# A change to a kernel

A Trainium2 kernel in raw Bass. Each change is traced through the code before it is run; then its result is given, and at the end why.

## The kernel

This version passes the check below. Parts that the changes do not touch are left out, as marked.

~~~python
from contextlib import ExitStack
import numpy as np
# ... lines 3 to 8 stand in the diff
AX = mybir.AxisListType
P = 128
LN_EPS = 1e-5
LEAKY = 0.01
FP4_BLOCK = 16
FP4_MAX = 6.0
FP4_TINY = 1e-12
GATE_FLOOR = 0.25
# ... lines 17 to 22 stand in the diff
    DEPTH = wq.shape[0]
    HEADS = 8
    DH = D // HEADS
    HID = w1.shape[2]
    HC = HID // P
    T = SEQ // P
    W = T * D
    HALF = W // 2
    TH = T // 2
    PIECES = 2 * HC
    ITEMS = DEPTH * B
# ... lines 34 to 44 left out
    ctx = ExitStack()
    with ctx:
        def sb(name, width, parts=P):
            return ctx.enter_context(nc.sbuf_tensor(name, [parts, width], F32))
        def sem(name):
            return ctx.enter_context(nc.semaphore(name))
        def after(eng, semaphore, value):
            if not (isinstance(value, int) and value <= 0):
                eng.wait_ge(semaphore, value)
        x_in = sb("x_in", B * W)
# ... lines 55 to 61 stand in the diff
        identity = sb("identity", P)
# ... lines 63 to 77 stand in the diff
        bn1, bn2, bn0 = sb("bn1", T * 6), sb("bn2", T * 6), sb("bn0", T * 6)
        mean1, mean2, mean0, row_total, row_gap, row_square = (sb(n, T) for n in ("mean1", "mean2", "mean0", "row_total", "row_gap", "row_square"))
        ve1, ve2, ve0, rstd1, rstd2, rstd0 = (sb(n, T) for n in ("ve1", "ve2", "ve0", "rstd1", "rstd2", "rstd0"))
# ... lines 81 to 98 stand in the diff
        f_turn_bank = [S1[:, n * HALF:n * HALF + IC * P] for n in range(2)]
        f_gate_bank = [ring[0][:, 0:INNER], mlp[0][:, 0:INNER]]
        f_up_bank = [ring[1][:, 0:INNER], mlp[1][:, 0:INNER]]
        def tile(buf, t):
            return buf[:, t * D:(t + 1) * D]
        def layer_col(kind, layer):
            return ln_cols[:, bass.ds(kind * DEPTH + layer, 1)]
        LN1W, LN1B, LN2W, LN2B = range(4)
        x_loaded = [sem(f"x_loaded{b}") for b in range(2)]
# ... lines 108 to 115 stand in the diff
        ln_turned, ln_ready = sem("ln_turned"), sem("ln_ready")
# ... lines 117 to 124 stand in the diff
        x_ready = sem("x_ready")
        bn1_done, mean1_steps, ve1_ready, rstd1_ready, norm1_ready = (
            sem(n) for n in ("bn1_done", "mean1_steps", "ve1_ready", "rstd1_ready", "norm1_ready"))
        t1_done, norm1_t_ready, k_done, q_done = (sem(n) for n in ("t1_done", "norm1_t_ready", "k_done", "q_done"))
        k_max_ready, k_exp_t_ready, k_turned, k_exp_ready, k_rec_ready = (
            sem(n) for n in ("k_max_ready", "k_exp_t_ready", "k_turned", "k_exp_ready", "k_rec_ready"))
        q_max_ready, q_shifted, q_exp_ready, q_sum_ready, q_rec_ready, q_prob_ready, q_turned, q_prob_t_ready = (
            sem(n) for n in ("q_max_ready", "q_shifted", "q_exp_ready", "q_sum_ready", "q_rec_ready",
                             "q_prob_ready", "q_turned", "q_prob_t_ready"))
        z_done, z_n_ready, z_turned, z_t_ready, ctx_done, ctx_t_ready, ctx_o_done, ctx_o_ready = (
# ... lines 135 to 144 stand in the diff
        f_gated, f_x1_ready, f_bn_done, f_mean_steps, f_ve_ready, f_rstd_ready, f_centred, f_h_ready = (
            sem(n) for n in ("f_gated", "f_x1_ready", "f_bn_done", "f_mean_steps", "f_ve_ready", "f_rstd_ready",
# ... lines 147 to 160 left out
        def _(sp):
            sp.dma_start(cond_s[:, 0:D], cond).then_inc(cond_loaded, 16)
            sp.dma_start(wmod_s, wmod).then_inc(wmod_loaded, 16)
            for n, rows in enumerate((ln1_w, ln1_b, ln2_w, ln2_b)):
# ... lines 165 to 175 stand in the diff
                sp.dma_start(x_in[:, b * W:(b + 1) * W], x_rows[b]).then_inc(x_rest_loaded, 16)
            def load_layer(l):
                after(sp, k_done, l * B)
                sp.dma_start(wk_s[:, :], wk[bass.ds(l, 1)].rearrange("l f o -> f (l o)")).then_inc(wk_ready, 16)
                after(sp, q_done, l * B)
                sp.dma_start(wq_s[:, :], wq[bass.ds(l, 1)].rearrange("l f o -> f (l o)")).then_inc(wq_ready, 16)
                after(sp, ctx_done, l * B)
# ... lines 183 to 190 stand in the diff
            load_layer(0)
            with sp.Fori(1, DEPTH) as l:
                load_layer(l)
            sp.wait_ge(attn_done, ITEMS)
# ... lines 195 to 199 left out
            sp.dma_start(f_w[:, 2 * IC * D:WCOLS], w_down).then_inc(f_w_loaded, 16)
            with sp.Fori(0, B) as b:
                sp.wait_ge(f_out_ready, 2 * b + 2)
                sp.dma_start(out_rows[bass.ds(b, 1)].rearrange("b p k -> p (b k)"),
# ... lines 204 to 220 stand in the diff
            emit(2, hid=True, quant=True)
            with engine.Fori(3, UNITS - 1) as v:
# ... lines 223 to 228 left out
        def _(pe):
# ... lines 230 to 237 left out
            for b in range(B):
                o = pair[b * 2 * D // W]
                c = b * 2 * D % W
# ... lines 241 to 298 stand in the diff
                    for t in range(T):
                        last = nc.tensor.transpose(tile(S0, t), tile(norm1, t), identity[:, :])
# ... lines 301 to 303 left out
                if attention:
# ... lines 305 to 311 left out
                    pe.wait_ge(wq_ready, 16 * (i // B + 1))
# ... lines 313 to 332 stand in the diff
                        last = nc.tensor.matmul(S1[:, 0:D], tile(k_exp, t), tile(norm1, t),
# ... lines 334 to 360 stand in the diff
                    pe.wait_ge(ctx_o_ready, i + 1)
                    pe.wait_ge(q_prob_t_ready, i + 1)
# ... lines 363 to 368 stand in the diff
            for n in range(2):
# ... lines 370 to 421 left out
        def _(act):
            act.wait_ge(cond_loaded, 16)
            act.activation(cond_s[:, D:2 * D], cond_s[:, 0:D], ACT.Exp, scale=-1.0).then_inc(cond_exp, 1)
# ... lines 425 to 442 stand in the diff
                    if t == 0:
                        act.wait_ge(rstd2_ready, j + 1)
                        after(act, t2_done, j)
                    last = act.activation(tile(norm2, t), x_all[:, bass.ds((j % B) * W + t * D, D)], ACT.Identity,
# ... lines 447 to 495 stand in the diff
            for n in range(2):
                act.activation(f_wt[:, n * INNER:(n + 1) * INNER], pair[n][:, 0:INNER], ACT.Copy).then_inc(f_w_ready, 1)
            act.activation(f_wt[:, 2 * INNER:2 * INNER + (IC - 1) * D], ring[0][:, 0:(IC - 1) * D], ACT.Copy).then_inc(f_w_ready, 1)
# ... lines 499 to 523 left out
        def _(dve):
# ... lines 525 to 537 left out
            def row_stats(src, bn, mean_out, ve, tiles, bn_done, mean_steps, ve_ready, n):
# ... lines 539 to 543 left out
                part = bn[:, 0:6 * tiles].rearrange("p (t k) -> p k t", k=6)
# ... lines 545 to 563 left out
            def front_apply(b):
                for t in range(T):
                    last = nc.vector.scalar_tensor_tensor(
                        out=x_all[:, bass.ds(b * W + t * D, D)], in0=x_in[:, bass.ds(b * W + t * D, D)],
                        scalar=mean0[:, t:t + 1], in1=mod_in[:, bass.ds(b * 2 * D + D, D)],
                        op0=ALU.subtract, op1=ALU.mult)
                last.then_inc(centred0, 1)
                dve.wait_ge(centred0, b + 1)
                dve.wait_ge(rstd0_ready, b + 1)
                for t in range(T):
                    last = nc.vector.scalar_tensor_tensor(
                        out=x_all[:, bass.ds(b * W + t * D, D)], in0=x_all[:, bass.ds(b * W + t * D, D)],
                        scalar=rstd0[:, t:t + 1], in1=mod_in[:, bass.ds(b * 2 * D, D)], op0=ALU.mult, op1=ALU.add)
                    if t % TH == TH - 1:
                        last.then_inc(front_ready, 1)
# ... lines 579 to 587 left out
            def normalise1(j):
                dve.wait_ge(rstd1_ready, j + 1)
                after(dve, z_done, j)
                for t in range(T):
# ... lines 592 to 606 stand in the diff
                    nc.vector.tensor_reduce(k_neg_max, S1[:, :], AX.X, ALU.max, negate=True).then_inc(k_max_ready, 1)
                    dve.wait_ge(q_done, i + 1)
                    nc.vector.tensor_reduce(q_max[:, :], heads(S0[:, :]), AX.X, ALU.max).then_inc(q_max_ready, 1)
                    dve.wait_ge(q_max_ready, i + 1)
                    after(dve, q_exp_ready, i)
# ... lines 612 to 617 stand in the diff
                    dve.wait_ge(k_exp_t_ready, i + 1)
                    nc.vector.reciprocal(k_rec, k_sum).then_inc(k_rec_ready, 1)
                    dve.wait_ge(q_exp_ready, i + 1)
                    nc.vector.tensor_reduce(q_sum[:, :], heads(q_exp), AX.X, ALU.add).then_inc(q_sum_ready, 1)
                    dve.wait_ge(q_sum_ready, i + 1)
                    after(dve, q_prob_ready, i)
# ... lines 624 to 653 stand in the diff
                    dve.wait_ge(ln_ready, 1)
# ... lines 655 to 664 left out
            front_apply(0)
            stats1(0, True)
# ... lines 667 to 687 stand in the diff
            def spread(ap, n):
                return ap.unsqueeze(2).to_broadcast((P, n, FP4_BLOCK))
            def block_scales(src, top, scale, inv, steps, at):
                nc.vector.tensor_reduce(top[:, :], blocks(src), AX.X, ALU.max, apply_absolute_value=True).then_inc(steps, 1)
# ... lines 692 to 764 left out
        def _(pool):
# ... lines 766 to 777 left out
            def root(rstd, ve, tiles, ve_count, rstd_ready):
                return pool.tensor_tensor(rstd[:, 0:tiles], ve[:, 0:tiles], minus_half[:, 0:tiles], ALU.pow).then_inc(rstd_ready, 1)
            def front_root(b):
                pool.wait_ge(ve0_ready, b + 1)
                after(pool, front_ready, 2 * b)
                root(rstd0, ve0, T, b + 1, rstd0_ready)
            def root1(j):
# ... lines 785 to 798 stand in the diff
                    pool.wait_ge(q_rec_ready, i + 1)
                    after(pool, q_turned, i)
                    pool.tensor_tensor(q_prob.rearrange("p (g d) -> p g d", d=DH), q_exp.rearrange("p (g d) -> p g d", d=DH),
                                       q_rec[:, :].unsqueeze(2).to_broadcast((P, GROUPS, DH)), ALU.mult).then_inc(q_prob_ready, 1)
                if front:
                    front_root(i + 2)
            front_root(0)
# ... lines 806 to 812 stand in the diff
                pool.memset(f_w[REST:P, c:c + D], 0.0).then_inc(f_w_padded, 1)
# ... lines 814 to 876 left out
~~~

## The check

Each version is built for the chip and then run in the instruction-level simulator with its race detector on. The run must end, and the outputs must be finite and agree with the reference within bounds. A version can fail by a data race, a semaphore race, a deadlock, NaN or inf, wrong values, a read of memory that it has not written, or a refusal by the build. The simulator fills memory that was never written with NaN and refuses most reads of bytes that still belong to an earlier tile. The race detector takes semaphore waits and drains, with what follows from them, as order. Queue order serves between TensorE's matmuls and transposes, except in the row-tile case below; on another engine it does not order a compute instruction's write after an earlier compute instruction's read, whatever the distance. It also counts as data races, when nothing orders them, two engines on one PSUM bank and 32-partition quadrant, reads included; two matmuls from different row tiles of one tiling mode into one bank and quadrant; and two Pool instructions in which different Q7 cores both read or both write the same 16 partitions, the cores being counted from each operand's start partition. A wait on an engine's compute instruction covers its earlier compute instructions. Most reads of SBUF or PSUM bytes last written under another tensor's name are refused, padding included.

## Change 1, to the kernel above

~~~diff
--- before.py
+++ after.py
@@ -3,6 +3,7 @@
 import concourse.bass as bass
 from concourse import mybir
 F32 = mybir.dt.float32
+F16 = mybir.dt.float16
 I32 = mybir.dt.int32
 ALU = mybir.AluOpType
 ACT = mybir.ActivationFunctionType
@@ -17,6 +18,8 @@
 EXPONENT_BITS = 0x7F800000
 ROUND_MAGIC = 1.5 * 2.0 ** 22
 TIES_DOWN = 1.0 - 2.0 ** -24
+ROW_SIZE, WEIGHT_SIZE = 2.0 ** 11, 2.0 ** 12
+BOUND_FLOOR = 2.0 ** -60
 def adaln_block(nc, x, ln1_w, ln1_b, wq, wk, wv, wo, bo, ln2_w, ln2_b, w1, w2,
                 w_gate, w_up, w_down, cond, wmod, out):
     B, SEQ, D = x.shape
@@ -55,7 +58,14 @@
         x_all = sb("x_all", B * W)
         mod_in = sb("mod_in", B * 2 * D)
         mod_out = sb("mod_out", B * 4 * D)
-        linear = sb("linear", DEPTH * D)
+        w1_halves = sb("w1_halves", DEPTH * HID)
+        w1_hi = w1_halves[:, 0:DEPTH * HID // 2].bitcast(F16)
+        w1_lo = w1_halves[:, DEPTH * HID // 2:DEPTH * HID].bitcast(F16)
+        bounds = sb("bounds", 2 * DEPTH)
+        row_bounds = sb("row_bounds", P, 2 * DEPTH)
+        down_rows = sb("down_rows", 2 * P, 2 * DEPTH)
+        downs = sb("downs", 2 * DEPTH)
+        ups = sb("ups", 3 * DEPTH)
         bo_rows = sb("bo_rows", DEPTH * D)
         ln_rows = sb("ln_rows", D, 4 * DEPTH)
         ln_cols = sb("ln_cols", 4 * DEPTH)
@@ -63,15 +73,16 @@
         head_mask = sb("head_mask", D)
         minus_half = sb("minus_half", T)
         wk_s, wq_s, wv_s, wo_s = (sb(n, D) for n in ("wk_s", "wq_s", "wv_s", "wo_s"))
-        w1_s, w2_s = sb("w1_s", HID), sb("w2_s", HC * D)
-        arena = sb("arena", 10 * W)
-        stage = arena[:, 0:DEPTH * 2 * HID]
+        w2_s = sb("w2_s", HC * D)
+        arena = sb("arena", 11 * W)
         (k_exp_t, k_exp, q_shift, q_exp, q_prob, q_prob_t,
-         norm1, norm1_t, norm2, norm2_t) = (arena[:, n * W:(n + 1) * W] for n in range(10))
+         norm1, norm1_t, norm2, norm2_t, norm2_halves) = (arena[:, n * W:(n + 1) * W] for n in range(11))
+        norm2_hi, norm2_lo = norm2_halves[:, 0:HALF].bitcast(F16), norm2_halves[:, HALF:W].bitcast(F16)
         hidden_t = sb("hidden_t", HC * W)
+        stage = hidden_t[:, 0:DEPTH * HID]
+        cond_b = hidden_t[:, DEPTH * HID:DEPTH * HID + W]
         small = sb("small", 4 * D)
         z_n, z_t, ctx_t, ctx_o = (small[:, n * D:(n + 1) * D] for n in range(4))
-        w1_t = sb("w1_t", 2 * HID)
         cols = sb("cols", 4)
         k_neg_max, k_sum, k_rec = (cols[:, n:n + 1] for n in range(3))
         q_max, q_sum, q_rec = (sb(n, GROUPS) for n in ("q_max", "q_sum", "q_rec"))
@@ -81,18 +92,18 @@
         nmean2, nmr2 = sb("nmean2", T), sb("nmr2", T)
         cond_s = sb("cond_s", 5 * D, B)
         wmod_s = norm2_t[:, 0:6 * D]
-        cond_b = norm1_t
         f_act, f_up, f_hid, f_hid_n, f_hid_m, f_hid_q = (arena[:, n * UH:(n + 1) * UH] for n in range(6))
         f_hid_q_t = arena[:, 6 * UH:6 * UH + IC * HALF]
         f_h, f_x_n, f_x_m, f_x_q = (mod_in[:, n * HALF:(n + 1) * HALF] for n in range(4))
-        f_x_q_t, f_out = w1_t[:, 0:HALF], w1_t[:, HALF:2 * HALF]
+        f_x_q_t, f_out = w1_halves[:, 0:HALF], w1_halves[:, HALF:2 * HALF]
         f_w, f_w_n, f_w_m, f_w_q = (arena[:, n * WCOLS:(n + 1) * WCOLS] for n in range(4))
         f_wt = hidden_t[:, 0:2 * INNER + IC * D]
         f_x_max, f_x_scale, f_x_inv = (sb(n, TH * XB) for n in ("f_x_max", "f_x_scale", "f_x_inv"))
         f_h_max, f_h_scale, f_h_inv = (sb(n, TH * IB) for n in ("f_h_max", "f_h_scale", "f_h_inv"))
         f_w_max, f_w_scale, f_w_inv = (sb(n, WCOLS // FP4_BLOCK) for n in ("f_w_max", "f_w_scale", "f_w_inv"))
         pair = [ctx.enter_context(nc.psum_tensor(f"pair{n}", [P, W], F32)) for n in range(2)]
-        ring = [ctx.enter_context(nc.psum_tensor(f"ring{n}", [P, HALF], F32)) for n in range(2)]
+        ring_pair = ctx.enter_context(nc.psum_tensor("ring_pair", [P, W], F32))
+        ring = [ring_pair[:, n * HALF:(n + 1) * HALF] for n in range(2)]
         mlp = [ctx.enter_context(nc.psum_tensor(f"mlp{n}", [P, HALF], F32)) for n in range(2)]
         S0, S1 = pair
         f_x_bank, f_down_bank = S0[:, 0:HALF], S0[:, HALF:W]
@@ -108,8 +119,8 @@
         x_rest_loaded = sem("x_rest_loaded")
         cond_loaded, wmod_loaded, ln_loaded, bo_loaded, stage_loaded = (
             sem(n) for n in ("cond_loaded", "wmod_loaded", "ln_loaded", "bo_loaded", "stage_loaded"))
-        wk_ready, wq_ready, wv_ready, wo_ready, w1_ready, w2_ready = (
-            sem(n + "_ready") for n in ("wk", "wq", "wv", "wo", "w1", "w2"))
+        wk_ready, wq_ready, wv_ready, wo_ready, w2_ready = (
+            sem(n + "_ready") for n in ("wk", "wq", "wv", "wo", "w2"))
         const_steps, identity_ready, mask_ready = (sem(n) for n in ("const_steps", "identity_ready", "mask_ready"))
         cond_exp, cond_steps, cond_silu, cond_turned, cond_ready = (
             sem(n) for n in ("cond_exp", "cond_steps", "cond_silu", "cond_turned", "cond_ready"))
@@ -117,8 +128,9 @@
         mod_in_done, mod_in_copied, mod_in_ready = (sem(n) for n in ("mod_in_done", "mod_in_copied", "mod_in_ready"))
         mod_out_done, mod_out_copied, mod_out_steps = (
             sem(n) for n in ("mod_out_done", "mod_out_copied", "mod_out_steps"))
-        w1_turned, w1_t_ready, linear_done, linear_ready = (
-            sem(n) for n in ("w1_turned", "w1_t_ready", "linear_done", "linear_ready"))
+        bound_steps, bounds_ready, bounds_turned, downs_ready, downs_done, scales_ready, w1_hi_ready, w1_ready = (
+            sem(n) for n in ("bound_steps", "bounds_ready", "bounds_turned", "downs_ready", "downs_done", "scales_ready",
+                             "w1_hi_ready", "w1_ready"))
         bn0_done, mean0_steps, ve0_ready, rstd0_ready, centred0 = (
             sem(n) for n in ("bn0_done", "mean0_steps", "ve0_ready", "rstd0_ready", "centred0"))
         front_ready = sem("front_ready")
@@ -135,10 +147,11 @@
             sem(n) for n in ("z_done", "z_n_ready", "z_turned", "z_t_ready", "ctx_done", "ctx_t_ready",
                              "ctx_o_done", "ctx_o_ready"))
         attn_done, x_mid_ready = sem("attn_done"), sem("x_mid_ready")
-        bn2_done, mean2_steps, ve2_ready, pow2_done, rstd2_ready, norm2_ready, t2_done, norm2_t_ready = (
+        bn2_done, mean2_steps, ve2_ready, pow2_done, rstd2_ready, norm2_ready, t2_done, norm2_hi_ready, norm2_t_ready, norm2_lo_ready = (
             sem(n) for n in ("bn2_done", "mean2_steps", "ve2_ready", "pow2_done", "rstd2_ready", "norm2_ready",
-                             "t2_done", "norm2_t_ready"))
-        hidden_done, hidden_ready = sem("hidden_done"), sem("hidden_ready")
+                             "t2_done", "norm2_hi_ready", "norm2_t_ready", "norm2_lo_ready"))
+        hidden_done, hidden_copied = sem("hidden_done"), sem("hidden_copied")
+        hidden_ready = sem("hidden_ready")
         mlp_done = sem("mlp_done")
         f_w_loaded, f_w_padded, f_w_steps, f_w_turned, f_w_ready = (
             sem(n) for n in ("f_w_loaded", "f_w_padded", "f_w_steps", "f_w_turned", "f_w_ready"))
@@ -165,11 +178,7 @@
                 sp.dma_start(ln_rows[n * DEPTH:(n + 1) * DEPTH, :], rows).then_inc(ln_loaded, 16)
             for b in range(2):
                 sp.dma_start(x_in[:, b * W:(b + 1) * W], x_rows[b]).then_inc(x_loaded[b], 16)
-            st = stage[:, :].rearrange("p (l k) -> p l k", l=DEPTH)
-            sp.dma_start(st[:, :, 0:HID], w1.rearrange("l f h -> f l h")).then_inc(stage_loaded, 16)
-            for l in range(DEPTH):
-                sp.dma_start(st[:, l, HID:2 * HID].rearrange("p (c o) -> p c o", c=HC),
-                             w2[l].rearrange("(c p) o -> p c o", p=P)).then_inc(stage_loaded, 16)
+            sp.dma_start(stage.rearrange("p (l k) -> p l k", l=DEPTH), w1.rearrange("l f h -> f l h")).then_inc(stage_loaded, 16)
             bo_src = bo.rearrange("l o -> (l o)").rearrange("(a k) -> a k", a=1)
             sp.dma_start(bo_rows[:, :], bo_src.to_broadcast((P, DEPTH * D))).then_inc(bo_loaded, 16)
             for b in range(2, B):
@@ -183,8 +192,6 @@
                 sp.dma_start(wv_s[:, :], wv[bass.ds(l, 1)].rearrange("l f o -> f (l o)")).then_inc(wv_ready, 16)
                 after(sp, ctx_o_done, l * B)
                 sp.dma_start(wo_s[:, :], wo[bass.ds(l, 1)].rearrange("l f o -> f (l o)")).then_inc(wo_ready, 16)
-                after(sp, hidden_done, l * B * PIECES)
-                sp.dma_start(w1_s[:, :], w1[bass.ds(l, 1)].rearrange("l f o -> f (l o)")).then_inc(w1_ready, 16)
                 after(sp, mlp_done, l * B * 2)
                 sp.dma_start(w2_s[:, :].rearrange("p (c o) -> p c o", c=HC),
                              w2[bass.ds(l, 1)].rearrange("l (c p) o -> p (l c) o", p=P)).then_inc(w2_ready, 16)
@@ -204,17 +211,19 @@
                              x_all[:, bass.ds(b * W, W)]).then_inc(f_stored, 16)
             sp.wait_ge(f_stored, 16 * B)
         def phases(emit, engine):
-            emit(0, front=True)
-            emit(1, first=True, front=True)
-            emit(2, first=True, second=True, front=True)
-            with engine.Fori(3, B - 2) as i:
-                emit(i, first=True, second=True, front=True)
-            emit(B - 2, first=True, second=True, layer0=True)
+            emit(0, front=True, prepare=True)
+            emit(1, norm=True, front=True)
+            emit(2, norm=True, first=True, front=True)
+            emit(3, norm=True, first=True, second=True, front=True)
+            with engine.Fori(4, B - 2) as i:
+                emit(i, norm=True, first=True, second=True, front=True)
+            emit(B - 2, norm=True, first=True, second=True, layer0=True)
             with engine.Fori(B - 1, ITEMS - 1) as i:
-                emit(i, first=True, second=True)
-            emit(ITEMS - 1, first=True, second=True, ahead=False)
-            emit(ITEMS, attention=False, first=True, second=True, ahead=False)
-            emit(ITEMS + 1, attention=False, second=True, ahead=False)
+                emit(i, norm=True, first=True, second=True)
+            emit(ITEMS - 1, norm=True, first=True, second=True, ahead=False)
+            emit(ITEMS, attention=False, norm=True, first=True, second=True, ahead=False)
+            emit(ITEMS + 1, attention=False, first=True, second=True, ahead=False)
+            emit(ITEMS + 2, attention=False, second=True, ahead=False)
         def ffn_phases(emit, engine):
             emit(0)
             emit(1, hid=True)
@@ -241,58 +250,49 @@
                 last = nc.tensor.matmul(o[:, c:c + 2 * D], tile(cond_b, b), wmod_s[:, 0:2 * D], start=True, stop=True)
                 if b % (B // 2) == B // 2 - 1:
                     last.then_inc(mod_in_done, 1)
-            for b in range(B):
-                after(pe, mod_out_copied, b - 1)
-                nc.tensor.matmul(ring[b % 2][:, :], tile(cond_b, b), wmod_s[:, 2 * D:6 * D],
-                                 start=True, stop=True).then_inc(mod_out_done, 1)
-            pe.wait_ge(stage_loaded, 16 * (DEPTH + 1))
             pe.wait_ge(mod_in_copied, 2)
-            for l in range(DEPTH + 1):
-                if l < DEPTH:
-                    after(pe, w1_t_ready, l - 1)
-                    for c in range(HC):
-                        last = nc.tensor.transpose(pair[l % 2][:, c * P:(c + 1) * P],
-                                                   stage[:, l * 2 * HID + c * P:l * 2 * HID + (c + 1) * P], identity[:, :])
-                    last.then_inc(w1_turned, 1)
-                if l >= 1:
-                    m = l - 1
-                    pe.wait_ge(w1_t_ready, m + 1)
-                    if m < 2:
-                        pe.wait_ge((cond_ready, ln_ready)[m], 1)
-                    after(pe, linear_ready, m - 1)
-                    for c in range(HC):
-                        last = nc.tensor.matmul(mlp[m % 2][:, 0:D], w1_t[:, (m % 2) * HID + c * P:(m % 2) * HID + (c + 1) * P],
-                                                stage[:, m * 2 * HID + HID + c * D:m * 2 * HID + HID + (c + 1) * D],
-                                                start=(c == 0), stop=(c == HC - 1))
-                    last.then_inc(linear_done, 1)
-            pe.wait_ge(linear_ready, DEPTH)
-            pe.wait_ge(mod_out_copied, B)
+            def prepare_mod_out(batches):
+                for b in batches:
+                    after(pe, mod_out_copied, b - 1)
+                    nc.tensor.matmul(ring[b % 2], tile(cond_b, b), wmod_s[:, 2 * D:6 * D],
+                                     start=True, stop=True).then_inc(mod_out_done, 1)
+            def prepare_scales():
+                pe.wait_ge(bounds_ready, 1)
+                nc.tensor.transpose(mlp[0][0:2 * DEPTH, 0:P], bounds[:, :], identity[:, :]).then_inc(bounds_turned, 1)
+                pe.wait_ge(downs_ready, 1)
+                nc.tensor.matmul(mlp[1][:, 0:2 * DEPTH], down_rows[:, P:2 * P], identity[0:2 * DEPTH, 0:2 * DEPTH],
+                                 start=True, stop=True).then_inc(downs_done, 1)
             def second_mlp(j, tiles):
                 for t in tiles:
                     h = t // TH
                     o = mlp[h][:, (t % TH) * D:(t % TH + 1) * D]
                     if t % TH == 0:
-                        pe.wait_ge(hidden_ready, PIECES * j + HC * (h + 1))
+                        pe.wait_ge(hidden_ready, 2 * j + h + 1)
                         if t == 0:
                             pe.wait_ge(w2_ready, 16 * (j // B + 1))
                         after(pe, x_ready, 2 * (j - 1) + h + 1)
-                    nc.tensor.matmul(o, tile(norm2_t, t), linear[:, bass.ds((j // B) * D, D)], start=True, stop=False)
                     for c in range(HC):
                         last = nc.tensor.matmul(o, hidden_t[:, c * W + t * D:c * W + (t + 1) * D],
-                                                w2_s[:, c * D:(c + 1) * D], start=False, stop=(c == HC - 1))
+                                                w2_s[:, c * D:(c + 1) * D], start=(c == 0), stop=(c == HC - 1))
                     if t % TH == TH - 1:
                         last.then_inc(mlp_done, 1)
             def first_mlp(j, pieces):
                 for n in pieces:
                     h, c = n // HC, n % HC
+                    hi = w1_hi[:, bass.ds((j // B) * HID + c * P, P)]
+                    lo = w1_lo[:, bass.ds((j // B) * HID + c * P, P)]
+                    rows_hi, rows_lo = (a[:, h * HALF:(h + 1) * HALF] for a in (norm2_hi, norm2_lo))
+                    pe.wait_ge(w1_ready, DEPTH)
                     if n == 0:
                         pe.wait_ge(norm2_t_ready, j + 1)
-                        pe.wait_ge(w1_ready, 16 * (j // B + 1))
-                    after(pe, hidden_ready, PIECES * j + n - 1)
-                    nc.tensor.matmul(ring[n % 2][:, :], w1_s[:, c * P:(c + 1) * P],
-                                     norm2_t[:, h * HALF:(h + 1) * HALF], start=True, stop=True).then_inc(hidden_done, 1)
-            def emit(i, attention=True, first=False, second=False, ahead=True, front=False, layer0=False):
-                j, k = i - 1, i - 2
+                    after(pe, hidden_copied, PIECES * j + n - 1)
+                    nc.tensor.matmul(ring[n % 2], hi, rows_hi, start=True, stop=False)
+                    nc.tensor.matmul(ring[n % 2], lo, rows_hi, start=False, stop=False)
+                    pe.wait_ge(w1_ready, DEPTH)
+                    pe.wait_ge(norm2_lo_ready, j + 1)
+                    nc.tensor.matmul(ring[n % 2], hi, rows_lo, start=False, stop=True).then_inc(hidden_done, 1)
+            def emit(i, attention=True, norm=False, first=False, second=False, ahead=True, front=False, layer0=False, prepare=False):
+                m, j, k = i - 1, i - 2, i - 3
                 if attention:
                     pe.wait_ge(norm1_ready, i + 1)
                     after(pe, q_prob_t_ready, i)
@@ -313,20 +313,21 @@
                     for t in range(T):
                         last = nc.tensor.matmul(tile(S0, t), tile(norm1_t, t), wq_s[:, :], start=True, stop=True)
                     last.then_inc(q_done, 1)
+                if prepare:
+                    prepare_mod_out(range(0, B // 2))
                 if second:
-                    second_mlp(k, range(2, T))
+                    second_mlp(k, range(2, 4))
                 if attention:
                     pe.wait_ge(k_exp_t_ready, i + 1)
                     for t in range(T):
                         last = nc.tensor.transpose(tile(S1, t), tile(k_exp_t, t), identity[:, :])
                     last.then_inc(k_turned, 1)
                 if first:
-                    pe.wait_ge(norm2_ready, j + 1)
-                    if attention:
-                        pe.wait_ge(q_shifted, i + 1)
-                    for t in range(T):
-                        last = nc.tensor.transpose(tile(S0, t), tile(norm2, t), identity[:, :])
-                    last.then_inc(t2_done, 1)
+                    first_mlp(j, range(0, 1))
+                if second:
+                    second_mlp(k, range(4, 5))
+                if prepare:
+                    prepare_mod_out(range(B // 2, B))
                 if attention:
                     pe.wait_ge(k_exp_ready, i + 1)
                     for t in range(T):
@@ -334,27 +335,37 @@
                                                 start=(t == 0), stop=(t == T - 1))
                     last.then_inc(z_done, 1)
                 if first:
-                    first_mlp(j, range(0, 2))
+                    first_mlp(j, range(1, 2))
+                if second:
+                    second_mlp(k, range(5, 6))
                 if attention:
                     pe.wait_ge(z_n_ready, i + 1)
                     nc.tensor.transpose(S1[:, HALF:HALF + D], z_n, identity[:, :]).then_inc(z_turned, 1)
                 if first:
-                    first_mlp(j, range(2, 4))
+                    first_mlp(j, range(2, 3))
+                if second:
+                    second_mlp(k, range(6, 7))
                 if attention:
                     pe.wait_ge(z_t_ready, i + 1)
                     pe.wait_ge(wv_ready, 16 * (i // B + 1))
                     nc.tensor.matmul(S1[:, 0:D], wv_s[:, :], z_t, start=True, stop=True).then_inc(ctx_done, 1)
+                if first:
+                    first_mlp(j, range(3, 4))
+                if second:
+                    second_mlp(k, range(7, 8))
+                if attention:
+                    pe.wait_ge(ctx_t_ready, i + 1)
+                    pe.wait_ge(wo_ready, 16 * (i // B + 1))
+                    nc.tensor.matmul(S1[:, HALF:HALF + D], ctx_t, wo_s[:, :], start=True, stop=True).then_inc(ctx_o_done, 1)
+                if prepare:
+                    prepare_scales()
+                if first:
+                    first_mlp(j, range(4, 6))
+                if attention:
                     pe.wait_ge(q_prob_ready, i + 1)
-                    after(pe, norm2_t_ready, i)
                     for t in range(T):
                         last = nc.tensor.transpose(tile(S0, t), tile(q_prob, t), identity[:, :])
                     last.then_inc(q_turned, 1)
-                if first:
-                    first_mlp(j, range(4, 6))
-                if attention:
-                    pe.wait_ge(ctx_t_ready, i + 1)
-                    pe.wait_ge(wo_ready, 16 * (i // B + 1))
-                    nc.tensor.matmul(S1[:, HALF:HALF + D], ctx_t, wo_s[:, :], start=True, stop=True).then_inc(ctx_o_done, 1)
                 if first:
                     first_mlp(j, range(6, PIECES))
                 if attention:
@@ -363,6 +374,15 @@
                     for t in range(T):
                         last = nc.tensor.matmul(tile(S1, t), tile(q_prob_t, t), ctx_o, start=True, stop=True)
                     last.then_inc(attn_done, 1)
+                if norm:
+                    pe.wait_ge(norm2_ready, m + 1)
+                    if isinstance(m, int) and m == 0:
+                        pe.wait_ge(mod_out_copied, B)
+                    else:
+                        after(pe, hidden_copied, PIECES * m)
+                    for t in range(T):
+                        last = nc.tensor.transpose(tile(ring_pair, t), tile(norm2, t), identity[:, :])
+                    last.then_inc(t2_done, 1)
             phases(emit, pe)
             pe.wait_ge(f_w_steps, W_STEPS)
             pe.wait_ge(x_ready, 2 * ITEMS)
@@ -425,18 +445,6 @@
             for n in range(2):
                 act.wait_ge(mod_in_done, n + 1)
                 act.activation(mod_in[:, n * W:(n + 1) * W], pair[n][:, :], ACT.Copy).then_inc(mod_in_copied, 1)
-            for b in range(B):
-                act.wait_ge(mod_out_done, b + 1)
-                act.activation(mod_out[:, b * 4 * D:(b + 1) * 4 * D], ring[b % 2][:, :], ACT.Copy).then_inc(mod_out_copied, 1)
-            for l in range(DEPTH + 1):
-                if l < DEPTH:
-                    act.wait_ge(w1_turned, l + 1)
-                    after(act, linear_done, l - 1)
-                    act.activation(w1_t[:, (l % 2) * HID:(l % 2 + 1) * HID], pair[l % 2][:, 0:HID],
-                                   ACT.Copy).then_inc(w1_t_ready, 1)
-                if l >= 1:
-                    act.wait_ge(linear_done, l)
-                    act.activation(tile(linear, l - 1), mlp[(l - 1) % 2][:, 0:D], ACT.Copy, scale=LEAKY).then_inc(linear_ready, 1)
             act.wait_ge(ln_ready, 1)
             def normalise2(j, tiles):
                 for t in tiles:
@@ -447,49 +455,74 @@
                                           scale=rstd2[:, t:t + 1], bias=nmr2[:, t:t + 1])
                     if t == T - 1:
                         last.then_inc(norm2_ready, 1)
-            def relu(j, pieces):
+            def copy_hidden(j, pieces):
                 for n in pieces:
                     h, c = n // HC, n % HC
                     act.wait_ge(hidden_done, PIECES * j + n + 1)
-                    if n == 0:
-                        after(act, mlp_done, 2 * j)
-                    act.activation(hidden_t[:, c * W + h * HALF:c * W + (h + 1) * HALF], ring[n % 2][:, :], ACT.Relu,
-                                   scale=1.0 - LEAKY).then_inc(hidden_ready, 1)
-            def emit(i, attention=True, first=False, second=False, ahead=True, front=False, layer0=False):
-                j = i - 1
+                    if c == 0:
+                        after(act, mlp_done, 2 * (j - 1) + h + 1)
+                    act.activation(hidden_t[:, c * W + h * HALF:c * W + (h + 1) * HALF], ring[n % 2],
+                                   ACT.Copy).then_inc(hidden_copied, 1)
+            def prepare_mod_out(batches):
+                for b in batches:
+                    act.wait_ge(mod_out_done, b + 1)
+                    act.activation(mod_out[:, b * 4 * D:(b + 1) * 4 * D], ring[b % 2], ACT.Copy).then_inc(mod_out_copied, 1)
+            def prepare_w1():
+                act.wait_ge(scales_ready, 1)
+                for l in range(DEPTH):
+                    act.activation(w1_hi[:, l * HID:(l + 1) * HID], stage[:, l * HID:(l + 1) * HID], ACT.Copy,
+                                   scale=downs[:, DEPTH + l:DEPTH + l + 1]).then_inc(w1_hi_ready, 1)
+            def emit(i, attention=True, norm=False, first=False, second=False, ahead=True, front=False, layer0=False, prepare=False):
+                m, j = i - 1, i - 2
                 if attention:
                     act.wait_ge(t1_done, i + 1)
                     after(act, q_done, i)
                     act.activation(norm1_t, S0[:, :], ACT.Identity, scale=layer_col(LN1W, i // B),
                                    bias=layer_col(LN1B, i // B)).then_inc(norm1_t_ready, 1)
+                if first:
+                    act.wait_ge(t2_done, j + 1)
+                    if isinstance(j, int) and j == 0:
+                        act.wait_ge(scales_ready, 1)
+                    after(act, hidden_done, PIECES * j)
+                    act.activation(norm2_hi, ring_pair[:, :], ACT.Identity, scale=layer_col(LN2W, j // B),
+                                   bias=layer_col(LN2B, j // B)).then_inc(norm2_hi_ready, 1)
+                    act.wait_ge(scales_ready, 1)
+                    after(act, norm2_lo_ready, j)
+                    act.activation(norm2_t, ring_pair[:, :], ACT.Identity, scale=layer_col(LN2W, j // B),
+                                   bias=layer_col(LN2B, j // B)).then_inc(norm2_t_ready, 1)
+                if attention:
                     act.wait_ge(k_max_ready, i + 1)
                     after(act, k_turned, i)
                     after(act, k_rec_ready, i)
                     act.activation(k_exp_t, S1[:, :], ACT.Exp, bias=k_neg_max, accum_out=k_sum).then_inc(k_exp_t_ready, 1)
-                if first:
-                    normalise2(j, range(TH))
-                if attention:
+                if norm:
+                    normalise2(m, range(0, 4))
+                if first:
+                    copy_hidden(j, range(0, 1))
+                if prepare:
+                    prepare_mod_out(range(0, B // 2))
+                if attention:
+                    act.wait_ge(k_turned, i + 1)
+                    after(act, z_done, i)
+                    act.activation(k_exp, S1[:, :], ACT.Copy).then_inc(k_exp_ready, 1)
                     act.wait_ge(q_shifted, i + 1)
                     after(act, q_prob_ready, i)
                     act.activation(q_exp, q_shift, ACT.Exp).then_inc(q_exp_ready, 1)
                 if first:
-                    normalise2(j, range(TH, T))
-                if attention:
-                    act.wait_ge(k_turned, i + 1)
-                    after(act, z_done, i)
-                    act.activation(k_exp, S1[:, :], ACT.Copy).then_inc(k_exp_ready, 1)
-                if first:
-                    act.wait_ge(t2_done, j + 1)
-                    after(act, mlp_done, 2 * j)
-                    act.activation(norm2_t, S0[:, :], ACT.Identity, scale=layer_col(LN2W, j // B),
-                                   bias=layer_col(LN2B, j // B)).then_inc(norm2_t_ready, 1)
-                    relu(j, range(0, 4))
+                    copy_hidden(j, range(1, 2))
+                if norm:
+                    normalise2(m, range(4, T))
+                if first:
+                    copy_hidden(j, range(2, 6))
+                if prepare:
+                    prepare_mod_out(range(B // 2, B))
+                    prepare_w1()
                 if attention:
                     act.wait_ge(q_turned, i + 1)
                     after(act, attn_done, i)
                     act.activation(q_prob_t, S0[:, :], ACT.Copy).then_inc(q_prob_t_ready, 1)
                 if first:
-                    relu(j, range(4, PIECES))
+                    copy_hidden(j, range(6, PIECES))
             phases(emit, act)
             act.wait_ge(f_w_turned, 3)
             act.wait_ge(mlp_done, 2 * ITEMS)
@@ -592,15 +625,89 @@
                     last = nc.vector.tensor_scalar(tile(norm1, t), x_all[:, bass.ds((j % B) * W + t * D, D)],
                                                    mean1[:, t:t + 1], rstd1[:, t:t + 1], ALU.subtract, ALU.mult)
                 last.then_inc(norm1_ready, 1)
-            def add_mlp(j):
-                for h in range(2):
-                    dve.wait_ge(mlp_done, 2 * j + h + 1)
-                    xh = x_all[:, bass.ds((j % B) * W + h * HALF, HALF)]
-                    nc.vector.tensor_tensor(xh, mlp[h][:, :], xh, ALU.add).then_inc(x_ready, 1)
+            def add_mlp(j, h):
+                dve.wait_ge(mlp_done, 2 * j + h + 1)
+                xh = x_all[:, bass.ds((j % B) * W + h * HALF, HALF)]
+                nc.vector.scalar_tensor_tensor(out=xh, in0=mlp[h][:, :], scalar=ups[:, bass.ds(2 * DEPTH + j // B, 1)], in1=xh,
+                                               op0=ALU.mult, op1=ALU.add).then_inc(x_ready, 1)
+            def leaky(j, h):
+                dve.wait_ge(hidden_copied, PIECES * j + HC * (h + 1))
+                part = hidden_t[:, :].rearrange("p (c k) -> p c k", k=W)[:, :, h * HALF:(h + 1) * HALF]
+                nc.vector.scalar_tensor_tensor(out=part, in0=part, scalar=LEAKY, in1=part, op0=ALU.mult,
+                                               op1=ALU.max).then_inc(hidden_ready, 1)
             def heads(ap):
                 return ap.rearrange("p (g d) -> p g d", d=DH)
-            def emit(i, attention=True, first=False, second=False, ahead=True, front=False, layer0=False):
-                k = i - 2
+            def prepare_gates():
+                dve.wait_ge(mod_out_copied, B)
+                mo = mod_out[:, :].rearrange("p (b k) -> p b k", b=B)
+                nc.vector.tensor_scalar(mo[:, :, 2 * D:3 * D], mo[:, :, 2 * D:3 * D], 1.0, None, ALU.add).then_inc(mod_out_steps, 1)
+                for n, g in enumerate((mo[:, :, 0:D], mo[:, :, 3 * D:4 * D])):
+                    size = norm2.rearrange("p (b k) -> p b k", b=B)
+                    sign = norm2_halves.rearrange("p (b k) -> p b k", b=B)
+                    nc.vector.tensor_scalar(size, g, -1.0, GATE_FLOOR, ALU.mult, ALU.max).then_inc(mod_out_steps, 1)
+                    nc.vector.tensor_scalar(sign, g, 0.0, 2.0, ALU.is_ge, ALU.mult).then_inc(mod_out_steps, 1)
+                    dve.wait_ge(mod_out_steps, 4 * n + 3)
+                    nc.vector.tensor_tensor(size, size, g, ALU.max).then_inc(mod_out_steps, 1)
+                    dve.wait_ge(mod_out_steps, 4 * n + 4)
+                    nc.vector.scalar_tensor_tensor(out=g, in0=sign, scalar=-1.0, in1=size, op0=ALU.add,
+                                                   op1=ALU.mult).then_inc(mod_out_steps, 1)
+                    dve.wait_ge(mod_out_steps, 4 * n + 5)
+            def prepare_bounds():
+                w, b = (ln_cols[:, n * DEPTH:(n + 1) * DEPTH] for n in (LN2W, LN2B))
+                sizes = ups[:, 0:2 * DEPTH]
+                nc.vector.tensor_scalar(sizes, ln_cols[:, LN2W * DEPTH:(LN2B + 1) * DEPTH], -1.0, None, ALU.mult).then_inc(bound_steps, 1)
+                dve.wait_ge(stage_loaded, 16)
+                nc.vector.tensor_reduce(bounds[:, DEPTH:2 * DEPTH], stage.rearrange("p (l k) -> p l k", l=DEPTH), AX.X, ALU.max,
+                                        apply_absolute_value=True).then_inc(bound_steps, 1)
+                dve.wait_ge(bound_steps, 1)
+                nc.vector.tensor_tensor(sizes, sizes, ln_cols[:, LN2W * DEPTH:(LN2B + 1) * DEPTH], ALU.max).then_inc(bound_steps, 1)
+                dve.wait_ge(bound_steps, 3)
+                nc.vector.scalar_tensor_tensor(out=bounds[:, 0:DEPTH], in0=sizes[:, 0:DEPTH], scalar=1.01 * D ** 0.5,
+                                               in1=sizes[:, DEPTH:2 * DEPTH], op0=ALU.mult, op1=ALU.add).then_inc(bounds_ready, 1)
+            def power_of_two(ap):
+                return nc.vector.tensor_scalar(ap.bitcast(I32), ap.bitcast(I32), EXPONENT_BITS, None, ALU.bitwise_and)
+            def prepare_downs():
+                top = row_bounds[:, 0:1]
+                dve.wait_ge(bounds_turned, 1)
+                nc.vector.tensor_reduce(top, mlp[0][0:2 * DEPTH, 0:P], AX.X, ALU.max).then_inc(bound_steps, 1)
+                dve.wait_ge(bound_steps, 4)
+                nc.vector.tensor_scalar(top, top, BOUND_FLOOR, None, ALU.max).then_inc(bound_steps, 1)
+                dve.wait_ge(bound_steps, 5)
+                nc.vector.tensor_copy(down_rows[:, 0:P], top.to_broadcast((2 * DEPTH, P))).then_inc(bound_steps, 1)
+                dve.wait_ge(bound_steps, 6)
+                nc.vector.reciprocal(down_rows[:, P:2 * P], down_rows[:, 0:P]).then_inc(bound_steps, 1)
+                dve.wait_ge(bound_steps, 7)
+                power_of_two(down_rows[:, P:2 * P]).then_inc(downs_ready, 1)
+            def prepare_scales():
+                dve.wait_ge(downs_done, 1)
+                nc.vector.tensor_copy(downs[:, :], mlp[1][:, 0:2 * DEPTH]).then_inc(bound_steps, 1)
+                dve.wait_ge(bound_steps, 8)
+                nc.vector.reciprocal(ups[:, 0:2 * DEPTH], downs[:, :]).then_inc(bound_steps, 1)
+                dve.wait_ge(bound_steps, 9)
+                nc.vector.tensor_scalar(ups[:, 0:2 * DEPTH], ups[:, 0:2 * DEPTH], 1.5, None, ALU.mult).then_inc(bound_steps, 1)
+                dve.wait_ge(bound_steps, 10)
+                power_of_two(ups[:, 0:2 * DEPTH]).then_inc(bound_steps, 1)
+                dve.wait_ge(bound_steps, 11)
+                nc.vector.scalar_tensor_tensor(out=ups[:, 2 * DEPTH:3 * DEPTH], in0=ups[:, 0:DEPTH],
+                                               scalar=1.0 / (ROW_SIZE * WEIGHT_SIZE), in1=ups[:, DEPTH:2 * DEPTH],
+                                               op0=ALU.mult, op1=ALU.mult).then_inc(bound_steps, 1)
+                for kind in (LN2W, LN2B):
+                    col = ln_cols[:, kind * DEPTH:(kind + 1) * DEPTH]
+                    nc.vector.scalar_tensor_tensor(out=col, in0=col, scalar=ROW_SIZE, in1=downs[:, 0:DEPTH],
+                                                   op0=ALU.mult, op1=ALU.mult).then_inc(bound_steps, 1)
+                nc.vector.tensor_scalar(downs[:, DEPTH:2 * DEPTH], downs[:, DEPTH:2 * DEPTH], WEIGHT_SIZE, None,
+                                        ALU.mult).then_inc(bound_steps, 1)
+                dve.wait_ge(bound_steps, 15)
+                nc.vector.tensor_copy(row_bounds[:, 0:1], row_bounds[:, 0:1]).then_inc(scales_ready, 1)
+            def prepare_w1():
+                dve.wait_ge(scales_ready, 1)
+                for l in range(DEPTH):
+                    dve.wait_ge(w1_hi_ready, l + 1)
+                    nc.vector.scalar_tensor_tensor(out=w1_lo[:, l * HID:(l + 1) * HID], in0=stage[:, l * HID:(l + 1) * HID],
+                                                   scalar=downs[:, DEPTH + l:DEPTH + l + 1], in1=w1_hi[:, l * HID:(l + 1) * HID],
+                                                   op0=ALU.mult, op1=ALU.subtract).then_inc(w1_ready, 1)
+            def emit(i, attention=True, norm=False, first=False, second=False, ahead=True, front=False, layer0=False, prepare=False):
+                j, k = i - 2, i - 3
                 if attention:
                     dve.wait_ge(k_done, i + 1)
                     after(dve, k_exp_t_ready, i)
@@ -612,6 +719,8 @@
                     nc.vector.tensor_tensor(heads(q_shift), heads(S0[:, :]),
                                             q_max[:, :].unsqueeze(2).to_broadcast((P, GROUPS, DH)),
                                             ALU.subtract).then_inc(q_shifted, 1)
+                if second:
+                    add_mlp(k, 0)
                 if ahead:
                     stats1(i + 1, front or layer0)
                 if attention:
@@ -624,30 +733,44 @@
                     nc.vector.reciprocal(q_rec[:, :], q_sum[:, :]).then_inc(q_rec_ready, 1)
                 if front:
                     front_stats(i + 2)
-                if second:
-                    add_mlp(k)
+                if prepare:
+                    prepare_bounds()
                 if attention:
                     dve.wait_ge(z_done, i + 1)
                     dve.wait_ge(k_rec_ready, i + 1)
                     after(dve, z_turned, i)
                     nc.vector.tensor_scalar(z_n, S1[:, 0:D], k_rec, None, ALU.mult).then_inc(z_n_ready, 1)
+                if attention:
                     dve.wait_ge(z_turned, i + 1)
                     after(dve, ctx_done, i)
                     nc.vector.tensor_scalar(z_t, S1[:, HALF:HALF + D], layer_col(LN1W, i // B), layer_col(LN1B, i // B),
                                             ALU.mult, ALU.add).then_inc(z_t_ready, 1)
-                if ahead:
-                    normalise1(i + 1)
                 if attention:
                     dve.wait_ge(ctx_done, i + 1)
                     after(dve, ctx_o_done, i)
                     nc.vector.tensor_tensor(ctx_t, S1[:, 0:D], head_mask[:, :], ALU.mult).then_inc(ctx_t_ready, 1)
-                if front:
-                    front_apply(i + 2)
+                if first:
+                    leaky(j, 0)
                 if attention:
                     dve.wait_ge(ctx_o_done, i + 1)
                     after(dve, attn_done, i)
                     nc.vector.scalar_tensor_tensor(out=ctx_o, in0=bo_rows[:, bass.ds((i // B) * D, D)], scalar=1.0 / HEADS,
                                                    in1=S1[:, HALF:HALF + D], op0=ALU.mult, op1=ALU.add).then_inc(ctx_o_ready, 1)
+                if prepare:
+                    prepare_downs()
+                    prepare_gates()
+                    prepare_scales()
+                if second:
+                    add_mlp(k, 1)
+                if ahead:
+                    normalise1(i + 1)
+                if front:
+                    front_apply(i + 2)
+                if first:
+                    leaky(j, 1)
+                if prepare:
+                    prepare_w1()
+                if attention:
                     dve.wait_ge(attn_done, i + 1)
                     xi = x_all[:, bass.ds((i % B) * W, W)]
                     nc.vector.tensor_tensor(xi, S1[:, :], xi, ALU.add).then_inc(x_mid_ready, 1)
@@ -667,21 +790,6 @@
             front_stats(1)
             normalise1(0)
             front_apply(1)
-            dve.wait_ge(mod_out_copied, B)
-            mo = mod_out[:, :].rearrange("p (b k) -> p b k", b=B)
-            nc.vector.tensor_scalar(mo[:, :, 2 * D:3 * D], mo[:, :, 2 * D:3 * D], 1.0, None, ALU.add).then_inc(mod_out_steps, 1)
-            for n, g in enumerate((mo[:, :, 0:D], mo[:, :, 3 * D:4 * D])):
-                size = norm2.rearrange("p (b k) -> p b k", b=B)
-                sign = q_prob.rearrange("p (b k) -> p b k", b=B)
-                dve.wait_ge(linear_ready, DEPTH)
-                nc.vector.tensor_scalar(size, g, -1.0, GATE_FLOOR, ALU.mult, ALU.max).then_inc(mod_out_steps, 1)
-                nc.vector.tensor_scalar(sign, g, 0.0, 2.0, ALU.is_ge, ALU.mult).then_inc(mod_out_steps, 1)
-                dve.wait_ge(mod_out_steps, 4 * n + 3)
-                nc.vector.tensor_tensor(size, size, g, ALU.max).then_inc(mod_out_steps, 1)
-                dve.wait_ge(mod_out_steps, 4 * n + 4)
-                nc.vector.scalar_tensor_tensor(out=g, in0=sign, scalar=-1.0, in1=size, op0=ALU.add,
-                                               op1=ALU.mult).then_inc(mod_out_steps, 1)
-                dve.wait_ge(mod_out_steps, 4 * n + 5)
             phases(emit, dve)
             def blocks(ap):
                 return ap.rearrange("p (g k) -> p g k", k=FP4_BLOCK)
@@ -785,14 +893,18 @@
                 pool.wait_ge(ve1_ready, j + 1)
                 after(pool, norm1_ready, j)
                 root(rstd1, ve1, T, j + 1, rstd1_ready)
-            def emit(i, attention=True, first=False, second=False, ahead=True, front=False, layer0=False):
-                j = i - 1
-                if first:
-                    pool.wait_ge(ve2_ready, 2 * (j + 1))
-                    after(pool, norm2_ready, j)
-                    root(rstd2, ve2, T, j + 1, pow2_done)
-                    pool.wait_ge(pow2_done, j + 1)
+            def emit(i, attention=True, norm=False, first=False, second=False, ahead=True, front=False, layer0=False, prepare=False):
+                m, j = i - 1, i - 2
+                if norm:
+                    pool.wait_ge(ve2_ready, 2 * (m + 1))
+                    after(pool, norm2_ready, m)
+                    root(rstd2, ve2, T, m + 1, pow2_done)
+                    pool.wait_ge(pow2_done, m + 1)
                     pool.tensor_tensor(nmr2[:, :], nmean2[:, :], rstd2[:, :], ALU.mult).then_inc(rstd2_ready, 1)
+                if first:
+                    pool.wait_ge(norm2_t_ready, j + 1)
+                    after(pool, hidden_done, PIECES * j)
+                    pool.tensor_tensor(norm2_lo, norm2_t, norm2_hi, ALU.subtract).then_inc(norm2_lo_ready, 1)
                 if ahead:
                     root1(i + 1)
                 if attention:
@@ -806,7 +918,7 @@
             root1(0)
             front_root(1)
             phases(emit, pool)
-            pool.wait_ge(rstd2_ready, ITEMS)
+            pool.wait_ge(norm2_lo_ready, ITEMS)
             pool.wait_ge(attn_done, ITEMS)
             for n in range(2):
                 c = (n * IC + IC - 1) * D
~~~

### Trace

1. The hunks in order.
 - Constants: `F16`, `ROW_SIZE`, `WEIGHT_SIZE` and `BOUND_FLOOR` are added.
 - SBUF: `linear`, `w1_s` and `w1_t` go. `w1_halves`, the bound tiles and `norm2_halves` come. `stage` and `cond_b` move into `hidden_t`, and the arena becomes 11W.
 - PSUM: `ring_pair` replaces the two ring tensors. Semaphores are renamed or added.
 - SP: one w1 DMA fills `stage`, and the per-layer w1 load goes.
 - `phases`: the MLP is split into norm (i-1), first (i-2) and second (i-3), with `prepare` at item 0.
 - PE: fp16 three-product `first_mlp`, no linear term, and t2 transposes into `ring_pair` at the end of `emit`.
 - ACT: `norm2_hi`, `norm2_t`, `copy_hidden` and `prepare_w1`.
 - DVE: `leaky`, scaled `add_mlp`, gates, bounds and scales.
 - Pool: `norm2_lo`, and its final wait changes.

2. Sizes. The `range(6, PIECES)` calls, the PSUM total 16W bytes and the bank layouts fit W=1024, D=128, T=8, B=8, HC=4, PIECES=8. PSUM stays full at 16 KiB, and ring halves remain one bank each. Each fp16 view has twice its fp32 columns, so `w1_hi` holds DEPTH*512 elements and `norm2_hi` 1024. SBUF growth is W plus about DEPTH*384 words, less 1536 removed; the large tiles sum to about 160 KiB, under the limit. DEPTH is not printed; `cond_b` ends at DEPTH*512+1024, inside 4096 up to DEPTH 6.

3. Is `hidden_t` overwritten while `stage` or `cond_b` is still read? Its first write is `copy_hidden(0)` in `emit(2)`, after `hidden_done` 1. That matmul waits `w1_ready` DEPTH, from DVE's last `stage` read, which waited `w1_hi_ready` and so covers ACT's reads. PE's `cond_b` reads are earlier on PE and covered by the same `hidden_done`. `wmod_s` in `norm2_t` is first overwritten after `t2_done` 1. All three are ordered.

4. Waits that left with the linear block. PE lost `ln_ready` and the linear block's wait on `cond_ready`. ACT still has `act.wait_ge(ln_ready, 1)` before `norm1_t_ready`, and PE and then DVE (`k_done`) follow it. So `prepare_bounds` reads `ln_cols` behind that chain, and the downs matmul into `mlp[1]` is behind it too. `pe.wait_ge(mod_in_copied, 2)` still guards the pair banks.

5. `bound_steps` by hand: bounds 1, 2, 3; downs 4, 5, 6, 7; scales copy 8, reciprocal 9, times 1.5 10, mask 11, ups product 12, two columns 13 and 14, weight scale 15. Waits 1, 3, 4 to 11 and 15 match. `mod_out_steps` gives 1, then 2, 3, 4, 5, then 6, 7, 8, 9, against waits 3, 4, 5 and 7, 8, 9. One engine makes all increments of each, in order.

6. Does the gate scratch collide? `size` is norm2 and `sign` is norm2_halves. `normalise2(0)` waits `rstd2_ready` 1, which needs `ve2_ready` from DVE after the gates. `norm2_hi` comes later still. Between n=0 and n=1 the wait for 5 orders the reuse.

7. Trip `emit(0)`: can prepare deadlock? PE issues mod_out 0..3, k transposes, mod_out 4..7, z, ctx, ctx_o, then `prepare_scales`. ACT issues k_exp_t, copies 0..3, k_exp, q_exp, copies 4..7, then waits `scales_ready`. PE batch 6 needs five copies, and ACT reaches them since q_shifted and k_turned are earlier. DVE posts `bounds_ready` before z_n, waits `bounds_turned` after `ctx_o_ready`, posts `downs_ready`, does the gates, then waits `downs_done`. PE depends only on `downs_ready` there. ACT then writes w1_hi and takes q_turned, whose Pool input is independent. The phase completes.

8. Ring banks. The m=0 t2 waits `mod_out_copied` 8; in `emit(2)`, m=1 waits `hidden_copied` 8, all of j=0. `first_mlp` n=0 waits `norm2_t_ready` j+1, covering both ACT reads of `ring_pair`. Later n waits 8j+n-1 copies: n=2 needs 8j+1 and n=7 needs 8j+6, exactly the copy of n-2. No bank is shared with a live read.

9. The fp16 rows. ACT rewrites `norm2_hi` after `hidden_done` 8j; does that cover Pool's read for j-1? PE's product with `rows_lo` waited `norm2_lo_ready` j, so yes. `norm2_t` is rewritten after `norm2_lo_ready` j, and Pool rewrites `norm2_lo` after `hidden_done` 8j. Pool's operands are SBUF and start at partition 0, so each core stays on its own partitions.

10. Middle trip, i=10: m=9, j=8, k=7. PE second tiles 0..3 need `leaky(7,0)`, done by DVE at i=9. `add_mlp(7,0)` needs only these. ACT's copy of n=0 waits `mlp_done` 15, already issued. Copy n=4 waits 16, posted by tile 7 before ctx_o. DVE reaches ctx_t before `leaky(8,0)`, whose four copies follow `first_mlp` n=3. `leaky(8,1)` needs pieces 6 and 7, after q_turned; Pool's q_prob needs only q_rec and `root1`. PE's attention matmul has `ctx_o_ready` before that. t2 for 9 then waits copies 72, which ACT posts after q_prob_t. No cycle closes.

11. Last trips. `emit(ITEMS)` norms ITEMS-1, the next one runs `first` on it, and ITEMS+2 runs `second`. `mlp_done` and `x_ready` reach 2*ITEMS. Layer reuse: `stats1(i+1)` needs item i-7, finished at trip i-4. The w2 load waits `mlp_done` 2lB, met before item lB needs it.

12. Hidden overwrite: `copy_hidden` at c=0 waits `mlp_done` 2(j-1)+h+1, just the half about to be rewritten. `leaky` waits 8j+4 or 8j+8 copies, and `second_mlp` waits 2j+h+1.

13. Values. 1/bound with the mantissa masked gives at most 1/bound, so scaled rows stay within 2048 and weights within 4096, inside fp16. hi plus lo keeps about 22 bits; only lo times lo is dropped. The ups value is the reciprocal times 1.5 masked, an exact power, over 2^23. max(0.01x, x) commutes with a positive scale, so the removed linear term is replaced exactly.

14. Legality. The downs matmul is [2*DEPTH,128] by [2*DEPTH,2*DEPTH] into `mlp[1]`, fp32 out. PSUM writes remain fp32 by TensorE; the fp16 outputs go to SBUF. Each `scalar_tensor_tensor` has at most one PSUM input, as the Trainium skill's PSUM page demands of VectorE. SBUF operands start in one quadrant.

15. After the loop, `f_x_q_t` and `f_out` lie in `w1_halves`. The printed ACT stage waits `mlp_done` 2*ITEMS, behind every w1 read. The f_out writer is left out and gives no evidence of a fault.

16. No fault was found. The riskiest new access is ACT rewriting `norm2_hi` while Pool may still read it; `pe.wait_ge(norm2_lo_ready, j + 1)` ahead of `hidden_done` closes it. The forecast is a pass, with residual risk in the left-out lines and dtype handling.

Verdict before the run: it passes the check (chance of passing: 82 in 100).

### Result

The version passed the check.

## Why change 1 passed

A near version failed with a data race:

~~~text
RaceCondition: Serialization hazard (Pool instruction with Q7 core 6 writing SBUF partitions 96-111 then Pool instruction with Q7 core 0 writing SBUF partitions 96-111): the earlier instruction is Pool instruction #259 and engine Pool is only synchronized with Pool instructions through #258 when the current instruction issues; two Q7 cores both reading, or both writing, the same 16 SBUF partitions at the same time can corrupt data and hang the Pool engine (seen on trn2 hardware). Make the Pool engine wait for the earlier instruction's completion before it issues the current one.
Earlier instruction:
[cut]
~~~

From that version to this one:

~~~diff
--- before.py
+++ after.py
@@ -919,5 +919,5 @@
             front_root(1)
             phases(emit, pool)
-            pool.wait_ge(rstd2_ready, ITEMS)
+            pool.wait_ge(norm2_lo_ready, ITEMS)
             pool.wait_ge(attn_done, ITEMS)
             for n in range(2):
~~~

The easiest place to break is the end of Pool's stream. `phases` now includes `emit(ITEMS + 1, attention=False, first=True, ...)`, and the `emit(ITEMS + 2, ...)` after it gives Pool nothing to issue, so Pool's last instruction from `phases` is `pool.tensor_tensor(norm2_lo, norm2_t, norm2_hi, ALU.subtract)` for item ITEMS-1. The last `rstd2_ready` increment comes one trip earlier, in `emit(ITEMS)`, and the last `attn_done` in `emit(ITEMS - 1)`. Neither wait covers that subtraction.

Next comes `pool.memset(f_w[REST:P, c:c + D], 0.0)`. REST is not printed. The message has core 0 writing partitions 96-111, so the operand likely starts at 96. The subtraction starts at partition 0, so its core 6 writes the same 16 partitions.

The near version waits on `rstd2_ready`. Its message names cores 6 and 0 and says Pool is synchronized only through #258, with #259 open. #259 is likely the last subtraction: its own `hidden_done` wait already covers the one before it, through PE's wait on `norm2_lo_ready`.

`pool.wait_ge(norm2_lo_ready, ITEMS)` waits for that last instruction. The deciding rule, from the check and the message, is that two Pool instructions whose different cores both write the same 16 partitions need a wait or an explicit drain between them. The Trainium skill's GPSIMD page agrees that consecutive Pool instructions are no barrier between cores.

On a chip. No chip run of this version is shown, and a pass in the simulator leaves that open.

The trace in hindsight. The forecast was right, but no step tests the place where the near version failed. Step 1 notes that Pool's "final wait changes" and nothing takes it up. Step 9 checks the cores only for the subtraction, and step 16 names the `norm2_hi` reuse as the riskiest access; that reuse is closed by its quoted line.

Step 10 is false in "Pool's q_prob needs only q_rec and root1": Pool's queue first passes `ve2_ready`, `pow2_done` and `norm2_t_ready`, and the multiply also waits `after(pool, q_turned, i)`. The passing run shows no deadlock there.

Steps 2 and 14 rest on unprinted shapes and DEPTH, and step 15 on left-out code. The run settles the doubts of step 16 about left-out lines and dtypes for the simulator only.

To carry over. When a pipeline change adds a later last instruction to Pool's stream, check that a wait or an explicit drain before a following Pool write with another start partition covers that instruction, for instance a wait on its semaphore and final count, since a wait that covers only an earlier one can leave two Q7 cores on the same partitions.
